# A change to a kernel

A Trainium2 kernel in Tile for eight cores. Each change is traced through the code before it is run; then its result is given, and at the end why.

## The inputs

From the reference program:

~~~python
kernel_name = 'mk_decoder_postln_d1_seqx_r8_2f1f39'
~~~

The reference program's inputs, by name, type and shape, before any split over the cores:

~~~text
x: bfloat16 [16, 64, 512]
ctx_4096: bfloat16 [16, 64, 512]
L0_attn_w_gate: bfloat16 [1376, 512]
L0_attn_w_up: bfloat16 [1376, 512]
L0_attn_w_down: bfloat16 [512, 1376]
L0_xattn_Wq: bfloat16 [512, 512]
L0_xattn_bq: bfloat16 [512]
L0_xattn_Wk: bfloat16 [512, 512]
L0_xattn_bk: bfloat16 [512]
L0_xattn_Wv: bfloat16 [512, 512]
L0_xattn_bv: bfloat16 [512]
L0_xattn_interference: bfloat16 [16, 4, 4]
L0_xattn_amp: bfloat16 [1]
L0_xattn_Wo: bfloat16 [512, 512]
L0_xattn_bo: bfloat16 [512]
L0_ffn_W_base: bfloat16 [512, 512]
L0_ffn_b_base: bfloat16 [512]
L0_ffn_W_router: bfloat16 [8, 512]
L0_ffn_lora_A: bfloat16 [8, 16, 512]
L0_ffn_lora_B: bfloat16 [8, 512, 16]
~~~

## The kernel

This version passes the check below. Lines that stand in the diff are not repeated here, as marked.

~~~python
from concourse import mybir
Alu = mybir.AluOpType
Act = mybir.ActivationFunctionType
AX = mybir.AxisListType
bf = mybir.dt.bfloat16
f16 = mybir.dt.float16
f32 = mybir.dt.float32
u16 = mybir.dt.uint16
CORES = ("core_a", "core_b", "hbm")
I = 1376
IP = 1408
EPS = 1e-5
X = "L0_xattn_"
F = "L0_ffn_"
def input_shard_spec():
    return {"x": (CORES, None, None), "ctx_4096": (CORES, None, None)}
def kernel(tc, ins, outs):
    with (
        tc.sbuf_pool(name="sb", bufs=1) as sb,
        tc.psum_pool(name="ps", bufs=1) as ps,
        tc.manual_schedule(),
    ):
        body(tc, tc.nc, ins, outs, sb, ps)
def body(tc, nc, ins, outs, sb, ps):
    V, S, P, T = nc.vector, nc.scalar, nc.gpsimd, nc.tensor
    x = ins["x"].rearrange("b s h -> (b s) h")
    ctx = ins["ctx_4096"].rearrange("b s h -> (b s) h")
    wg, wu, wd = ins["L0_attn_w_gate"], ins["L0_attn_w_up"], ins["L0_attn_w_down"]
    out = outs[0].rearrange("b s h -> (b s) h")
# ... lines 30 to 38 stand in the diff
        return t
    def const(name, shape, dtype, value, eng=None):
        t = sb.tile(shape, dtype, name=name)
        (eng or V).memset(t[:], value)
        return t
    def keep_warm(tile, n, rhs=None, lhs=None):
        lhs = ones[:, 0:128] if lhs is None else lhs
        for _ in range(n):
            T.matmul(tile[:], lhs, ones[:] if rhs is None else rhs, start=True, stop=True, skip_group_check=True)
    def transpose4(src, tp, chunks=(0, 1, 2, 3)):
# ... lines 49 to 68 stand in the diff
    nc.sync.dma_start(out=wdT[:, 0:10, :], in_=wd[:, 0:1280], transpose=True)
    nc.sync.dma_start(out=wdT[:, 10, :], in_=wd[:, I - 128:I], transpose=True)
# ... lines 71 to 79 stand in the diff
    lb = sb.tile([128, 4, 8, 16], bf, name="lb")
    for c in range(4):
# ... lines 82 to 87 stand in the diff
        pattern=[[-1, 16], [0, 32]], compare_op=Alu.not_equal, fill=1.0, base=0, channel_multiplier=1)
    sel = const("sel", [64, 512], bf, 0.0, P)
    P.affine_select(
# ... lines 91 to 101 stand in the diff
    bdm = sb.tile([128, 32], f32, name="bdm")
    V.tensor_reduce(bdm[:], ident[:].rearrange("p (g j) -> p g j", j=4), axis=AX.X, op=Alu.add)
    bdmx = sb.tile([128, 32, 4], bf, name="bdmx")
    V.tensor_copy(bdmx[:], bdm[:].unsqueeze(2).to_broadcast([128, 32, 4]))
    eye4 = const("eye4", [128, 4, 4], f32, 0.0)
    for j in range(4):
        V.memset(eye4[:, j, j:j + 1], 1.0)
    gains = sb.tile([128, 5], f32, name="gains")
# ... lines 110 to 127 stand in the diff
    ones16 = const("ones16", [128, 128], f16, 1.0)
    junk = sb.tile([128, 512], f16, name="junk")
    sums = sb.tile([128, 1], f32, name="sums")
    def gate(i):
        a, b = blocks[i]
        hp = sc_tile(f"h{i}")
        for k in range(4):
            T.matmul(hp[:, 0:b - a], xT[:, k, :], wgT[i][:, k, :], start=(k == 0), stop=(k == 3))
        S.activation(s16[:, a:b], hp[:, 0:b - a], Act.Silu)
    def keys(i):
        a, b = blocks[i]
        V.tensor_scalar(ab[:, a:b].bitcast(u16), s16[:, a:b].bitcast(u16), 0x7FFF, None, op0=Alu.bitwise_and)
    n_sc = [0]
    def sc1(name):
        n_sc[0] += 1
        return sb.tile([128, 1], f32, name=f"{name}{n_sc[0]}")
    cmps = []
    def step(t, n, kt):
        c = sc1("c")
        cm = sb.tile([128, I], f16, name=f"cmp{n_sc[0]}")
        V.tensor_scalar(cm[:, 0:n], ab[:, 0:n], t[:], -float(n // 2), op0=Alu.is_gt, op1=Alu.add, accum_out=c[:])
        t2 = sc1("t")
        V.scalar_tensor_tensor(t2[:], c[:], kt, t[:], op0=Alu.mult, op1=Alu.add)
        cmps.append(cm)
        return t2
    su = sb.tile([128, I], bf, name="su")
    ub = sb.tile([128, I], bf, name="ub")
    def up(i):
        a, b = blocks[i]
        u = sc_tile(f"u{i}")
        for k in range(4):
            rhs = wuA[:, k, a:b] if i < 2 else wuB[:, k, :]
            T.matmul(u[:, 0:b - a], xT[:, k, :], rhs, start=(k == 0), stop=(k == 3))
# ... lines 161 to 166 stand in the diff
    rv = sb.tile([128, 4, 4], f32, name="rv")
    V.scalar_tensor_tensor(rv[:], apr[:, 0:16].rearrange("p (c m) -> p c m", c=4), asb[:],
                           mask4[:].unsqueeze(1).to_broadcast([128, 4, 4]), op0=Alu.mult, op1=Alu.add)
    ra = sb.tile([128, 4, 4, 4], f32, name="ra")
    V.scalar_tensor_tensor(ra[:], apr[:, 32:96].rearrange("p (c j m) -> p c j m", c=4, j=4), asb[:],
                           eye4[:].unsqueeze(1).to_broadcast([128, 4, 4, 4]), op0=Alu.mult, op1=Alu.add)
    tt = sb.tile([128, 4, 4, 4], bf, name="tt")
    for m in range(4):
        V.tensor_tensor(tt[:, m], ra[:, :, :, m], rv[:, :, m].unsqueeze(2).to_broadcast([128, 4, 4]), op=Alu.mult)
    sm = sb.tile([128, 4, 4, 128], bf, name="sm")
    for m in range(4):
        P.tensor_tensor(sm[:, m].rearrange("p c (g j) -> p c g j", j=4),
                        bdmx[:].unsqueeze(1).to_broadcast([128, 4, 32, 4]),
                        tt[:, m].unsqueeze(2).to_broadcast([128, 4, 32, 4]), op=Alu.mult)
    keys(0)
    t = sc1("t")
    V.tensor_scalar(t[:], sums[:], 0.75 / 512, None, op0=Alu.mult)
    kt0 = sb.tile([128, 2], f32, name="kt0")
# ... lines 185 to 191 stand in the diff
    keep_warm(y1, 2)
    t = step(t, 1024, kt0[:, 1:2])
    kt4 = sb.tile([128, 5], f32, name="kt4")
    V.tensor_scalar(kt4[:], gains[:], t[:], None, op0=Alu.mult)
    gate(2)
    keys(2)
    keep_warm(y1, 3)
    g = sb.tile([128, IP], bf, name="g")
    V.memset(g[:, 1280:1312], 0.0)
    R = sb.tile([128, 4, 128], bf, name="R")
    P.tensor_tensor(R[:].rearrange("p c (g j) -> p c g j", j=4), bdmx[:].unsqueeze(1).to_broadcast([128, 4, 32, 4]),
                    rv[:].unsqueeze(2).to_broadcast([128, 4, 32, 4]), op=Alu.mult)
    ctp = tp_tile("ctp")
    transpose4(cn, ctp)
    ctxT = sb.tile([128, 4, 128], bf, name="ctxT")
    S.copy(ctxT[:].rearrange("p c t -> p (c t)"), ctp[:, 0:512])
    wrTp = tp_tile("wrTp")
    for c in range(4):
        T.transpose(wrTp[:, 8 * c:8 * c + 8], wr[:, 128 * c:128 * (c + 1)], ident[0:8, 0:8])
    wrT = sb.tile([128, 4, 8], bf, name="wrT")
    S.copy(wrT[:].rearrange("p c e -> p (c e)"), wrTp[:, 0:32])
    t = step(t, I, kt4[:, 0:1])
    t = step(t, I, kt4[:, 1:2])
    up(0)
    up(1)
    keep_warm(y1, 2)
    t = step(t, I, kt4[:, 2:3])
    up(2)
    keep_warm(y1, 3, cmps[-1][:, 0:512], ones16[:])
    t = step(t, I, kt4[:, 3:4])
    keep_warm(y1, 3, cmps[-1][:, 0:512], ones16[:])
    t = step(t, I, kt4[:, 4:5])
    keep_warm(y1, 3, cmps[-1][:, 0:512], ones16[:])
    vbd = [const(f"vbd{b}", [128, 16, 2, 2, 9], bf, 0.0, P) for b in range(2)]
# ... lines 226 to 250 stand in the diff
        mv = sb.tile([128, 2], f32, name=f"mv{name}")
        V.bn_aggr(mv[:], st[:])
        ve = sb.tile([128, 1], f32, name=f"ve{name}")
        if eps is None:
            V.tensor_scalar(ve[:], mv[:, 1:2], EPS, None, op0=Alu.add)
        else:
            V.tensor_tensor(ve[:], mv[:, 1:2], eps[:], op=Alu.add)
# ... lines 258 to 268 stand in the diff
        T.matmul(kp[:, 128 * c:128 * (c + 1)], bias[:, 0, 128 * c:128 * (c + 1)], ones[:, 0:128], start=True, stop=False)
        for k in range(4):
# ... lines 271 to 474 stand in the diff
    V.max(m8[:], lgc[:])
    ld = sb.tile([128, 8], f32, name="ld")
    V.tensor_scalar(ld[:], lgc[:], m8[:, 0:1], None, op0=Alu.subtract)
    hhc = sb.tile([128, 128], f32, name="hhc")
# ... lines 479 to 485 stand in the diff
    rden = sb.tile([128, 1], f32, name="rden")
    V.reciprocal(rden[:], den[:])
# ... lines 488 to 509 stand in the diff
~~~

## The check

Each version is built for the chip and then run in the instruction-level simulator with its race detector on. The run must end, and the outputs must be finite and agree with the reference within bounds. A version can fail by a data race, a semaphore race, a deadlock, NaN or inf, wrong values, a read of memory that it has not written, or a refusal by the build. The simulator fills memory that was never written with NaN and refuses most reads of bytes that still belong to an earlier tile. Tile gives a tile its slot at its first write; tiles of one tag take their slots in the order in which the code first writes them, while other ready work may be reordered; a deadlock over slots is found when the kernel is built.

## Change 1, to the kernel above

~~~diff
--- before.py
+++ after.py
@@ -30,9 +30,13 @@
     def mm_tile(name):
         return ps.tile([128, 512], f32, name=name, tag="mm", bufs=2)
     def sc_tile(name):
-        return ps.tile([128, 512], f32, name=name, tag="sc", bufs=4)
+        return ps.tile([128, 512], f32, name=name, tag="sc", bufs=3)
+    def uu_tile(name):
+        return ps.tile([128, 512], f32, name=name, tag="uu", bufs=2)
+    def ut_tile(name):
+        return ps.tile([128, 1024], bf, name=name, tag="uu", bufs=2)
     def tp_tile(name):
-        return ps.tile([128, 1024], bf, name=name, tag="tp", bufs=2)
+        return ps.tile([128, 1024], bf, name=name, tag="tp", bufs=1)
     def t_load(name, src, shape, q=None):
         t = sb.tile(shape, bf, name=name)
         (q or nc.sync).dma_start(out=t[:], in_=src, transpose=True)
@@ -49,20 +53,23 @@
         for c in chunks:
             T.transpose(tp[:, 128 * c:128 * (c + 1)], src[:, 128 * c:128 * (c + 1)], ident[:])
     blocks = ((0, 512), (512, 1024), (1024, I))
-    wgT = [t_load("wgT0", wg[0:512, :], [128, 4, 512], S)]
+    wgT = []
+    inter = sb.tile([64, 4], bf, name="inter")
+    nc.sync.dma_start(out=inter[:], in_=ins[X + "interference"].rearrange("h i j -> (h i) j"))
+    wgT = [t_load(f"wgT{i}", wg[a:b, :], [128, 4, b - a]) for i, (a, b) in enumerate(blocks)]
     xn = sb.tile([128, 512], bf, name="xn")
-    nc.sync.dma_start(out=xn[:], in_=x)
-    wgT += [t_load(f"wgT{i}", wg[a:b, :], [128, 4, b - a]) for i, (a, b) in list(enumerate(blocks))[1:]]
+    S.dma_start(out=xn[:], in_=x)
+    inter16 = sb.tile([16, 16], bf, name="inter16")
+    S.dma_start(out=inter16[:], in_=ins[X + "interference"].rearrange("h i j -> h (i j)"))
+    amp = sb.tile([1, 1], bf, name="amp")
+    P.dma_start(out=amp[:], in_=ins[X + "amp"][:].unsqueeze(0))
     scr = const("scr", [128, 8], f32, 0.0)
     ones = const("ones", [128, 512], bf, 1.0)
     S.activation(scr[:, 0:1], scr[:, 1:2], Act.Silu)
-    inter = sb.tile([64, 4], bf, name="inter")
-    S.dma_start(out=inter[:], in_=ins[X + "interference"].rearrange("h i j -> (h i) j"))
-    inter16 = sb.tile([16, 16], bf, name="inter16")
-    S.dma_start(out=inter16[:], in_=ins[X + "interference"].rearrange("h i j -> h (i j)"))
-    amp = sb.tile([1, 1], bf, name="amp")
-    S.dma_start(out=amp[:], in_=ins[X + "amp"][:].unsqueeze(0))
     bias = const("bias", [128, 4, 512], bf, 0.0)
+    rk = const("rk", [128, 512], bf, 0.0)
+    cn = sb.tile([128, 512], bf, name="cn")
+    wr = sb.tile([8, 512], bf, name="wr")
     wuA = t_load("wuA", wu[0:1024, :], [128, 4, 1024])
     wuB = t_load("wuB", wu[1024:I, :], [128, 4, I - 1024])
     wdT = sb.tile([128, 11, 512], bf, name="wdT")
@@ -71,9 +78,6 @@
     wkT = t_load("wkT", ins[X + "Wk"][:, :], [128, 4, 512])
     wqT = t_load("wqT", ins[X + "Wq"][:, :], [128, 4, 512])
     wvT = t_load("wvT", ins[X + "Wv"][:, :], [128, 4, 512])
-    rk = sb.tile([128, 512], bf, name="rk")
-    nc.sync.dma_start(out=bias[0:1, 2, :], in_=ins[X + "bv"][:].unsqueeze(0))
-    nc.sync.dma_start(out=bias[0:1, 3, :], in_=ins[X + "bo"][:].unsqueeze(0))
     woT = t_load("woT", ins[X + "Wo"][:, :], [128, 4, 512])
     wbT = t_load("wbT", ins[F + "W_base"][:, :], [128, 4, 512])
     aT = t_load("aT", ins[F + "lora_A"].rearrange("e r d -> (e r) d"), [128, 4, 128])
@@ -82,6 +86,7 @@
         nc.sync.dma_start(out=lb[:, c], in_=ins[F + "lora_B"][:, 128 * c:128 * (c + 1), :].rearrange("e p r -> p e r"))
     ident = const("ident", [128, 128], bf, 0.0, P)
     P.affine_select(ident[:], ident[:], pattern=[[-1, 128]], compare_op=Alu.not_equal, fill=1.0, base=0, channel_multiplier=1)
+    P.dma_start(out=cn[:], in_=ctx)
     selh = const("selh", [16, 512], bf, 0.0, P)
     P.affine_select(
         selh[:].rearrange("p (c d) -> p c d", c=16), selh[:].rearrange("p (c d) -> p c d", c=16),
@@ -91,11 +96,9 @@
         sel[:].rearrange("p (c d i) -> p c d i", c=16, d=8), sel[:].rearrange("p (c d i) -> p c d i", c=16, d=8),
         pattern=[[-4, 16], [0, 8], [-1, 4]], compare_op=Alu.not_equal, fill=1.0, base=0, channel_multiplier=1)
     mhalf = const("mhalf", [128, 1], f32, -0.5, P)
-    cn = sb.tile([128, 512], bf, name="cn")
-    wr = sb.tile([8, 512], bf, name="wr")
-    P.dma_start(out=bias[0:1, 0, :], in_=ins[X + "bk"][:].unsqueeze(0))
-    P.dma_start(out=bias[0:1, 1, :], in_=ins[X + "bq"][:].unsqueeze(0))
-    P.dma_start(out=cn[:], in_=ctx)
+    for i, n in enumerate(("bk", "bq", "bv", "bo")):
+        P.dma_start(out=bias[0:1, i, :], in_=ins[X + n][:].unsqueeze(0))
+    P.dma_start(out=rk[0:1, :], in_=ins[F + "b_base"][:].unsqueeze(0))
     P.dma_start(out=wr[:], in_=ins[F + "W_router"][:, :])
     mask4 = sb.tile([128, 4], f32, name="mask4")
     V.tensor_reduce(mask4[:], ident[:].rearrange("p (g j) -> p j g", j=4), axis=AX.X, op=Alu.add)
@@ -110,18 +113,12 @@
     for i, gain in enumerate((1.0, 0.75, 0.6, 0.5, 0.4)):
         V.memset(gains[:, i:i + 1], gain / 590.0)
     y1 = mm_tile("y1")
-    keep_warm(y1, 6)
+    keep_warm(y1, 4)
     xtp = tp_tile("xtp")
     transpose4(xn, xtp)
     xT = sb.tile([128, 4, 128], bf, name="xT")
     V.tensor_copy(xT[:].rearrange("p c t -> p (c t)"), xtp[:, 0:512])
-    apr = sc_tile("apr")
-    for c in range(4):
-        T.matmul(apr[:, 32 + 16 * c:48 + 16 * c], selh[:, 128 * c:128 * (c + 1)], inter16[:], start=True, stop=True)
-    for c in range(4):
-        T.matmul(apr[:, 4 * c:4 * c + 4], sel[:, 128 * c:128 * (c + 1)], inter[:], start=True, stop=True)
-    T.matmul(apr[:, 16:17], ones[0:1, 0:128], amp[:], start=True, stop=True)
-    keep_warm(y1, 1)
+    keep_warm(y1, 3)
     s16 = sb.tile([128, I], f16, name="s16")
     ab = sb.tile([128, I], f16, name="ab")
     cmp = sb.tile([128, I], f16, name="cmp")
@@ -161,6 +158,13 @@
         S.copy(ub[:, a:b], u[:, 0:b - a])
         P.tensor_tensor(su[:, a:b], s16[:, a:b], ub[:, a:b], op=Alu.mult)
     gate(0)
+    apr = sc_tile("apr")
+    for c in range(4):
+        T.matmul(apr[:, 32 + 16 * c:48 + 16 * c], selh[:, 128 * c:128 * (c + 1)], inter16[:], start=True, stop=True)
+    for c in range(4):
+        T.matmul(apr[:, 4 * c:4 * c + 4], sel[:, 128 * c:128 * (c + 1)], inter[:], start=True, stop=True)
+    T.matmul(apr[:, 16:17], ones[0:1, 0:128], amp[:], start=True, stop=True)
+    keep_warm(y1, 2)
     S.activation(junk[:], s16[:, 0:512], Act.Abs, accum_out=sums[:])
     asb = sb.tile([128, 1], f32, name="asb")
     V.tensor_scalar(asb[:], apr[:, 16:17], 0.1, None, op0=Alu.mult)
@@ -185,7 +189,6 @@
     V.tensor_scalar(kt0[:, 0:1], sums[:], 0.75 / 512 / 220.0, None, op0=Alu.mult)
     V.tensor_scalar(kt0[:, 1:2], sums[:], 0.75 / 512 / 440.0, None, op0=Alu.mult)
     t = step(t, 512, kt0[:, 0:1])
-    keep_warm(y1, 3)
     t = step(t, 512, kt0[:, 0:1])
     gate(1)
     keys(1)
@@ -226,25 +229,30 @@
     for b in range(2):
         P.memset(vbd[b][0:64, :, :, 0, 8:9], 1.0)
         P.memset(vbd[b][64:128, :, :, 1, 8:9], 1.0)
-    P.memset(rk[:], 0.0)
-    nc.sync.dma_start(out=rk[1:2, :], in_=ins[F + "b_base"][:].unsqueeze(0))
-    ms = const("ms", [128, 128], bf, 0.0, P)
+    msm = const("msm", [128, 128], bf, 0.0, P)
+    mss = const("mss", [128, 128], bf, 0.0, P)
+    rw = const("rw", [128, 512], bf, 0.0, P)
+    sel2 = const("sel2", [128, 8, 2, 64], bf, 0.0, P)
+    P.affine_select(
+        sel2[:].rearrange("p n j k -> p (n j) k"), sel2[:].rearrange("p n j k -> p (n j) k"),
+        pattern=[[-1, 16], [0, 64]], compare_op=Alu.not_equal, fill=1.0, base=0, channel_multiplier=1)
+    mxq = [const(f"mxq{c}", [128, 128], bf, 0.0, P) for c in range(4)]
     for a, b, o in ((0, 512, 0), (512, 1024, 512), (1024, 1280, 1024), (1280, I, 1312)):
         V.tensor_scalar(cmp[:, a:b], ab[:, a:b], t[:], None, op0=Alu.is_gt)
         V.tensor_tensor(g[:, o:o + b - a], cmp[:, a:b], su[:, a:b], op=Alu.mult)
-    gT = sb.tile([128, 11, 128], bf, name="gT")
+    gT = [sb.tile([128, 4, 128], bf, name=f"gT{q}") for q in range(3)]
     for q in range(3):
         lo, hi = 4 * q, min(4 * q + 4, 11)
-        tp = tp_tile(f"gtp{q}")
+        tp = ut_tile(f"gtp{q}")
         for c in range(lo, hi):
             T.transpose(tp[:, 128 * (c - lo):128 * (c - lo + 1)], g[:, 128 * c:128 * (c + 1)], ident[:])
-        S.copy(gT[:, lo:hi, :].rearrange("p c t -> p (c t)"), tp[:, 0:128 * (hi - lo)])
+        S.copy(gT[q][:, 0:hi - lo, :].rearrange("p c t -> p (c t)"), tp[:, 0:128 * (hi - lo)])
         if q < 2:
             keep_warm(y1, 2)
     S.activation(scr[:, 2:3], scr[:, 1:2], Act.Exp)
     T.matmul(y1[:], ident[:], xn[:], start=True, stop=False, skip_group_check=True)
     for c in range(11):
-        T.matmul(y1[:], gT[:, c, :], wdT[:, c, :], start=False, stop=(c == 10), skip_group_check=True)
+        T.matmul(y1[:], gT[c // 4][:, c % 4, :], wdT[:, c, :], start=False, stop=(c == 10), skip_group_check=True)
     def stats(y, name, eps):
         st = sb.tile([128, 6], f32, name=f"st{name}")
         V.bn_stats(st[:], y[:])
@@ -258,11 +266,21 @@
         rs = sb.tile([128, 1], f32, name=f"rs{name}")
         P.tensor_tensor(rs[:], ve[:], mhalf[:], op=Alu.pow)
         return mv, ve, rs
-    def apply(y, dst, mv, rs, name, cut):
+    def apply(y, mv, rs, name):
         nb = sb.tile([128, 1], f32, name=f"nb{name}")
-        V.tensor_scalar(nb[:], mv[:, 0:1], rs[:], -1.0, op0=Alu.mult, op1=Alu.mult)
-        V.tensor_scalar(dst[:, 0:cut], y[:, 0:cut], mv[:, 0:1], rs[:], op0=Alu.subtract, op1=Alu.mult)
-        S.activation(dst[:, cut:512], y[:, cut:512], Act.Identity, bias=nb[:], scale=rs[:])
+        P.tensor_scalar(nb[:], mv[:, 0:1], rs[:], -1.0, op0=Alu.mult, op1=Alu.mult)
+        da, db = (sb.tile([128, 256], bf, name=f"x{name}{h}") for h in "ab")
+        V.tensor_scalar(da[:], y[:, 0:256], mv[:, 0:1], rs[:], op0=Alu.subtract, op1=Alu.mult)
+        S.activation(db[:], y[:, 256:512], Act.Identity, bias=nb[:], scale=rs[:])
+        return da, db
+    def transpose_halves(da, db, tp):
+        for c in range(4):
+            T.transpose(tp[:, 128 * c:128 * (c + 1)], (da, da, db, db)[c][:, 128 * (c % 2):128 * (c % 2) + 128], ident[:])
+    def evac_halves(tp, name):
+        ta, tb = (sb.tile([128, 2, 128], bf, name=f"{name}{h}") for h in "ab")
+        V.tensor_copy(ta[:].rearrange("p c t -> p (c t)"), tp[:, 0:256])
+        S.copy(tb[:].rearrange("p c t -> p (c t)"), tp[:, 256:512])
+        return [ta[:, 0, :], ta[:, 1, :], tb[:, 0, :], tb[:, 1, :]]
     mv1, ve1, rs1 = stats(y1, "1", None)
     kp = sc_tile("kp")
     for c in range(4):
@@ -271,204 +289,199 @@
             T.matmul(kp[:, 128 * c:128 * (c + 1)], wkT[:, k, 128 * c:128 * (c + 1)], ctxT[:, k, :], start=False, stop=(k == 3))
     kpre = sb.tile([128, 4, 128], bf, name="kpre")
     S.copy(kpre[:].rearrange("p c k -> p (c k)"), kp[:])
-    x1 = sb.tile([128, 512], bf, name="x1")
-    apply(y1, x1, mv1, rs1, "1", 256)
-    k4 = sb.tile([128, 4, 4, 128], bf, name="k4")
-    def k4_mm(c):
-        k4p = sc_tile(f"k4p{c}")
+    x1a, x1b = apply(y1, mv1, rs1, "1")
+    k4 = [sb.tile([128, 2, 4, 64], bf, name=f"k4{c}") for c in range(4)]
+    def k4_mm(c, tile):
         for m in range(4):
-            T.matmul(k4p[:, 128 * m:128 * (m + 1)], sm[:, m, c, :], kpre[:, c, :], start=True, stop=True)
-        return k4p
+            T.matmul(tile[:, 128 * m:128 * (m + 1)], sm[:, m, c, :], kpre[:, c, :], start=True, stop=True)
+        return tile
     def k4_evac(c, k4p, on_act):
-        dst, src = k4[:, :, c, :], k4p[:].rearrange("p (m k) -> p m k", m=4)
+        dst, src = k4[c][:].rearrange("p b m k -> p m b k"), k4p[:].rearrange("p (m b k) -> p m b k", m=4, b=2)
         S.copy(dst, src) if on_act else V.tensor_copy(dst, src)
-    k4p0, k4p1 = k4_mm(0), k4_mm(1)
+    k4p0, k4p1 = k4_mm(0, sc_tile("k4p0")), k4_mm(1, sc_tile("k4p1"))
     x1p = tp_tile("x1p")
-    transpose4(x1, x1p)
-    x1T = sb.tile([128, 4, 128], bf, name="x1T")
-    xd = x1T[:].rearrange("p c t -> p (c t)")
-    V.tensor_copy(xd[:, 0:256], x1p[:, 0:256])
-    S.copy(xd[:, 256:512], x1p[:, 256:512])
+    transpose_halves(x1a, x1b, x1p)
+    x1T = evac_halves(x1p, "x1T")
     k4_evac(0, k4p0, True)
-    k4_evac(1, k4p1, False)
-    qp = mm_tile("qp")
-    qT = sb.tile([128, 4, 128], bf, name="qT")
-    qd = qT[:].rearrange("p c t -> p (c t)")
-    def q_mm(c):
-        T.matmul(qp[:, 128 * c:128 * (c + 1)], bias[:, 1, 128 * c:128 * (c + 1)], ones[:, 0:128], start=True, stop=False)
-        for k in range(4):
-            T.matmul(qp[:, 128 * c:128 * (c + 1)], wqT[:, k, 128 * c:128 * (c + 1)], x1T[:, k, :], start=False, stop=(k == 3))
-    for c in range(4):
-        q_mm(c)
-    V.tensor_copy(qd[:, 0:256], qp[:, 0:256])
-    S.copy(qd[:, 256:512], qp[:, 256:512])
-    k4p2, k4p3 = k4_mm(2), k4_mm(3)
-    osb = sb.tile([128, 512], bf, name="osb")
-    oT = sb.tile([128, 4, 128], bf, name="oT")
-    pT = [sb.tile([128, 4, 128], bf, name=f"pT{i}") for i in range(8)]
-    scs, mxs, pb, avs, tps = {}, {}, {}, {}, {}
-    def scores(cp, rs_):
-        for r in rs_:
-            scs[4 * cp + r] = sc_tile(f"sc{cp}{r}")
+    k4_evac(1, k4p1, True)
+    qT = {}
+    def q_pair(h, on_act):
+        qp = mm_tile(f"qp{h}")
         for c2 in range(2):
-            c = 2 * cp + c2
+            c = 2 * h + c2
+            o = qp[:, 128 * c2:128 * (c2 + 1)]
+            T.matmul(o, bias[:, 1, 128 * c:128 * (c + 1)], ones[:, 0:128], start=True, stop=False)
+            for k in range(4):
+                T.matmul(o, wqT[:, k, 128 * c:128 * (c + 1)], x1T[k], start=False, stop=(k == 3))
+        t_ = sb.tile([128, 2, 128], bf, name=f"qT{h}")
+        d = t_[:].rearrange("p c t -> p (c t)")
+        S.copy(d, qp[:, 0:256]) if on_act else V.tensor_copy(d, qp[:, 0:256])
+        qT[2 * h], qT[2 * h + 1] = t_[:, 0, :], t_[:, 1, :]
+    q_pair(0, False)
+    pT, mxT, avs, osb, oT = {}, {}, {}, {}, {}
+    def score_max(c):
+        for rr in range(2):
+            sc = sc_tile(f"sc{c}{rr}")
             for b in range(2):
-                for r in rs_:
+                for r2 in range(2):
+                    r = 2 * rr + r2
                     pr = slice(32 * r, 32 * r + 32)
-                    T.matmul(
-                        scs[4 * cp + r][64 * b:64 * b + 64, 256 * c2:256 * c2 + 256],
-                        qT[pr, c, 64 * b:64 * b + 64], k4[pr, :, c, 64 * b:64 * b + 64],
-                        start=(c2 == 0), stop=False, skip_group_check=True, tile_position=(32 * r, 64 * b))
-    def maxes(i):
-        mxs[i] = sb.tile([128, 8], bf, name=f"mx{i}")
-        V.tensor_reduce(mxs[i][:], scs[i][:].rearrange("p (s k) -> p s k", k=64), axis=AX.X, op=Alu.max, negate=True)
-    def subexp(i):
-        T.matmul(scs[i][:], ident[:], mxs[i][:].unsqueeze(2).to_broadcast([128, 8, 64]), start=False, stop=True, skip_group_check=True)
-        pb[i] = sb.tile([128, 512], bf, name=f"p{i}")
-        S.activation(pb[i][:], scs[i][:], Act.Exp, scale=8.0 ** -0.5)
-    def ptrans(i):
-        tps[i] = tp_tile(f"ptp{i}")
-        transpose4(pb[i], tps[i])
-    def pevac(i):
-        d = pT[i][:].rearrange("p i t -> p (i t)")
-        V.tensor_copy(d[:, 0:256], tps[i][:, 0:256])
-        S.copy(d[:, 256:512], tps[i][:, 256:512])
-    def av_mm(i):
-        cp, r = divmod(i, 4)
-        if r == 0:
-            avs[cp] = mm_tile(f"av{cp}")
-        for c2 in range(2):
+                    T.matmul(sc[64 * b:64 * b + 64, 256 * r2:256 * r2 + 256], qT[c][pr, 64 * b:64 * b + 64],
+                             k4[c][pr, b].rearrange("p m k -> p (m k)"), start=(r2 == 0), stop=(r2 == 1),
+                             skip_group_check=True, tile_position=(32 * r, 64 * b))
+            V.tensor_reduce(mxq[c][:, 8 * rr:8 * rr + 8], sc[:].rearrange("p (s k) -> p s k", k=64), axis=AX.X, op=Alu.max, negate=True)
+    def max_t(c):
+        tp = tp_tile(f"mxp{c}")
+        T.transpose(tp[:, 0:128], mxq[c][:], ident[:])
+        mxT[c] = sb.tile([128, 128], bf, name=f"mxT{c}")
+        S.copy(mxT[c][:], tp[:, 0:128])
+    def exps(c):
+        pT[c] = []
+        us = [uu_tile(f"u{c}{rr}") for rr in range(2)]
+        for rr in range(2):
+            for n in range(4):
+                T.matmul(us[rr][:, 128 * n:128 * (n + 1)], sel2[:, 4 * rr + n].rearrange("p j k -> p (j k)"), mxT[c][:],
+                         start=(n == 0), stop=False, skip_group_check=True)
+        for rr in range(2):
             for mp in range(2):
-                h = 4 * c2 + r
+                for b in range(2):
+                    for r2 in range(2):
+                        r = 2 * rr + r2
+                        pr = slice(32 * r, 32 * r + 32)
+                        o = 256 * r2 + 128 * mp + 64 * b
+                        T.matmul(us[rr][:, o:o + 64], k4[c][pr, b, 2 * mp:2 * mp + 2].rearrange("p m k -> p (m k)"),
+                                 qT[c][pr, 64 * b:64 * b + 64], start=False, stop=(mp == 1 and b == 1), skip_group_check=True,
+                                 tile_position=(32 * r, 0))
+            p = sb.tile([128, 2, 2, 2, 64], bf, name=f"p{c}{rr}")
+            S.activation(p[:].rearrange("p r m b q -> p (r m b q)"), us[rr][:], Act.Exp, scale=8.0 ** -0.5)
+            pT[c].append(p)
+    def av_mm(c):
+        avs[c] = mm_tile(f"av{c}")
+        for r in range(4):
+            for mp in range(2):
                 for b in range(2):
                     T.matmul(
-                        avs[cp][64 * b:64 * b + 64, 36 * h + 18 * mp:36 * h + 18 * mp + 18],
-                        pT[i][:, 2 * c2 + mp, 64 * b:64 * b + 64],
-                        vbd[b][:, 8 * cp + h, mp].rearrange("p j d -> p (j d)"), start=True, stop=True)
-    def normalise(cp):
-        avv = avs[cp][:, 0:288].rearrange("p (h m d) -> p h m d", h=8, m=4)
-        ri = sb.tile([128, 8, 4], f32, name=f"ri{cp}")
+                        avs[c][64 * b:64 * b + 64, 36 * r + 18 * mp:36 * r + 18 * mp + 18],
+                        pT[c][r // 2][:, r % 2, mp, b, :],
+                        vbd[b][:, 4 * c + r, mp].rearrange("p j d -> p (j d)"), start=True, stop=True)
+    def normalise(c):
+        avv = avs[c][:, 0:144].rearrange("p (h m d) -> p h m d", h=4, m=4)
+        ri = sb.tile([128, 4, 4], f32, name=f"ri{c}")
         V.reciprocal(ri[:], avv[:, :, :, 8])
-        V.tensor_tensor(
-            osb[:, 256 * cp:256 * (cp + 1)].rearrange("p (h d m) -> p h m d", h=8, d=8),
-            avv[:, :, :, 0:8], ri[:].unsqueeze(3).to_broadcast([128, 8, 4, 8]), op=Alu.mult)
-    def o_trans(cp):
-        tp = tp_tile(f"otp{cp}")
-        transpose4(osb, tp, (2 * cp, 2 * cp + 1))
-        S.copy(oT[:, 2 * cp:2 * cp + 2, :].rearrange("p c t -> p (c t)"), tp[:, 256 * cp:256 * cp + 256])
+        osb[c] = sb.tile([128, 128], bf, name=f"osb{c}")
+        V.tensor_tensor(osb[c][:].rearrange("p (h d m) -> p h m d", h=4, d=8),
+                        avv[:, :, :, 0:8], ri[:].unsqueeze(3).to_broadcast([128, 4, 4, 8]), op=Alu.mult)
+    def o_trans(c):
+        tp = tp_tile(f"otp{c}")
+        T.transpose(tp[:, 0:128], osb[c][:], ident[:])
+        oT[c] = sb.tile([128, 128], bf, name=f"oT{c}")
+        S.copy(oT[c][:], tp[:, 0:128])
+    def o_proj(c):
+        T.matmul(y2[:], oT[c][:], woT[:, c, :], start=False, stop=(c == 3), skip_group_check=True)
     vT = sb.tile([128, 4, 2, 64], bf, name="vT")
     vps = {}
-    def v_pre(c):
-        if c == 0:
-            vps[0] = mm_tile("vps")
-        T.matmul(vps[0][:, 128 * c:128 * (c + 1)], bias[:, 2, 128 * c:128 * (c + 1)], ones[:, 0:128], start=True, stop=False)
-        for k in range(4):
-            T.matmul(vps[0][:, 128 * c:128 * (c + 1)], wvT[:, k, 128 * c:128 * (c + 1)], ctxT[:, k, :], start=False, stop=(k == 3))
-    def v_copy():
+    def v_pre():
+        vps[0] = mm_tile("vps")
+        for c in range(4):
+            T.matmul(vps[0][:, 128 * c:128 * (c + 1)], bias[:, 2, 128 * c:128 * (c + 1)], ones[:, 0:128], start=True, stop=False)
+            for k in range(4):
+                T.matmul(vps[0][:, 128 * c:128 * (c + 1)], wvT[:, k, 128 * c:128 * (c + 1)], ctxT[:, k, :], start=False, stop=(k == 3))
         S.copy(vT[:].rearrange("p c b k -> p (c b k)"), vps[0][:])
     def v_mix(b):
         vps[1 + b] = mm_tile(f"vp{b}")
         for c in range(4):
             for j in range(2):
                 T.matmul(vps[1 + b][64 * j:64 * j + 64, 128 * c:128 * (c + 1)], vT[:, c, b, :], R[:, c, :], start=True, stop=True)
-    def v_out(b, j):
-        pj = slice(64 * j, 64 * (j + 1))
-        src = vps[1 + b][pj, :].rearrange("p (h d n j) -> p h n j d", h=16, d=8, n=2, j=2)[:, :, :, j, :]
-        if j:
-            V.tensor_copy(vbd[b][pj, :, :, j, 0:8], src)
-        else:
+    def v_out(b):
+        for j in range(2):
+            pj = slice(64 * j, 64 * (j + 1))
+            src = vps[1 + b][pj, :].rearrange("p (h d n j) -> p h n j d", h=16, d=8, n=2, j=2)[:, :, :, j, :]
             S.copy(vbd[b][pj, :, :, j, 0:8], src)
-    scores(0, (0, 1, 2, 3))
-    y2 = lbT = None
+    score_max(0)
+    q_pair(1, True)
+    k4p2, k4p3 = k4_mm(2, uu_tile("k4p2")), k4_mm(3, uu_tile("k4p3"))
+    k4_evac(2, k4p2, True)
+    k4_evac(3, k4p3, True)
+    score_max(1)
+    max_t(0)
+    v_pre()
+    exps(0)
+    v_mix(0)
+    v_mix(1)
+    v_out(0)
+    score_max(2)
+    max_t(1)
+    exps(1)
+    v_out(1)
+    score_max(3)
+    max_t(2)
+    av_mm(0)
+    exps(2)
+    normalise(0)
+    y2 = sc_tile("y2")
+    T.matmul(y2[:, 0:256], ident[:], x1a[:], start=True, stop=False, skip_group_check=True)
+    T.matmul(y2[:, 256:512], ident[:], x1b[:], start=False, stop=False, skip_group_check=True)
+    T.matmul(y2[:], ones[:, 0:128], bias[:, 3, :], start=False, stop=False, skip_group_check=True)
+    max_t(3)
+    av_mm(1)
+    exps(3)
+    normalise(1)
+    o_trans(0)
+    o_proj(0)
+    av_mm(2)
+    normalise(2)
+    o_trans(1)
+    o_proj(1)
     a1b = sb.tile([128, 128], f32, name="a1b")
     w1b = sb.tile([128, 8], f32, name="w1b")
-    for s in range(12):
-        if s < 8:
-            maxes(s)
-        if s == 0:
-            k4_evac(2, k4p2, True)
-            k4_evac(3, k4p3, True)
-            v_pre(0)
-            v_pre(1)
-        if 1 <= s <= 8:
-            subexp(s - 1)
-        if s == 1:
-            v_pre(2)
-            v_pre(3)
-            v_copy()
-        if s == 3:
-            scores(1, (0, 1))
-        if s == 5:
-            scores(1, (2, 3))
-        if 2 <= s <= 9:
-            ptrans(s - 2)
-        if 3 <= s <= 10:
-            pevac(s - 3)
-        if s == 2:
-            v_mix(0)
-            v_mix(1)
-        if s in (3, 4):
-            v_out(s - 3, 0)
-            v_out(s - 3, 1)
-        if s == 5:
-            av_mm(0)
-            av_mm(1)
-        if s >= 6 and s - 4 < 8:
-            av_mm(s - 4)
-        if s == 8:
-            normalise(0)
-        if s == 9:
-            o_trans(0)
-            y2 = sc_tile("y2")
-            T.matmul(y2[:], ident[:], x1[:], start=True, stop=False, skip_group_check=True)
-            T.matmul(y2[:], ones[:, 0:128], bias[:, 3, :], start=False, stop=False, skip_group_check=True)
-        if s == 10:
-            for c in range(2):
-                T.matmul(y2[:], oT[:, c, :], woT[:, c, :], start=False, stop=False, skip_group_check=True)
-    normalise(1)
     ar = sc_tile("ar")
     for k in range(4):
         T.matmul(ar[:, 0:128], ones[:, 0:128], aT[:, k, :], start=(k == 0), stop=(k == 3))
     for k in range(4):
         T.matmul(ar[:, 128:136], ones[:, 0:128], wrT[:, k, :], start=(k == 0), stop=(k == 3))
+    av_mm(3)
+    normalise(3)
+    o_trans(2)
+    o_proj(2)
+    lbTp = ut_tile("lbTp")
+    for c in range(4):
+        T.transpose(lbTp[:, 128 * c:128 * (c + 1)], lb[:, c].rearrange("p e r -> p (e r)"), ident[:])
+    o_trans(3)
+    wbs = sc_tile("wbs")
+    T.matmul(wbs[:], ones[:, 0:128], wbT[:, 0, :], start=True, stop=False)
+    o_proj(3)
+    yba, ybb = (sb.tile([128, 256], bf, name=f"yb{h}") for h in "ab")
+    S.copy(ybb[:], y2[:, 256:512])
+    V.tensor_copy(yba[:], y2[:, 0:256])
     V.tensor_copy(a1b[:], ar[:, 0:128])
     V.tensor_copy(w1b[:], ar[:, 128:136])
-    o_trans(1)
-    wbs = sc_tile("wbs")
-    T.matmul(wbs[:], ones[:, 0:128], wbT[:, 0, :], start=True, stop=False)
-    for c in range(2, 4):
-        T.matmul(y2[:], oT[:, c, :], woT[:, c, :], start=False, stop=(c == 3), skip_group_check=True)
-    for k in range(1, 4):
-        T.matmul(wbs[:], ones[:, 0:128], wbT[:, k, :], start=False, stop=(k == 3))
-    yb = sb.tile([128, 512], bf, name="yb")
-    S.copy(yb[:, 256:512], y2[:, 256:512])
-    V.tensor_copy(yb[:, 0:256], y2[:, 0:256])
+    for k in range(1, 3):
+        T.matmul(wbs[:], ones[:, 0:128], wbT[:, k, :], start=False, stop=False)
     x2p = tp_tile("x2p")
-    transpose4(yb, x2p, (2, 3, 0, 1))
-    lbTp = tp_tile("lbTp")
-    for c in range(4):
-        T.transpose(lbTp[:, 128 * c:128 * (c + 1)], lb[:, c].rearrange("p e r -> p (e r)"), ident[:])
-    x2T = sb.tile([128, 4, 128], bf, name="x2T")
-    S.copy(x2T[:].rearrange("p c t -> p (c t)"), x2p[:, 0:512])
+    transpose_halves(yba, ybb, x2p)
+    x2T = evac_halves(x2p, "x2T")
+    T.matmul(wbs[:], ones[:, 0:128], wbT[:, 3, :], start=False, stop=True)
     mv2, ve2, rs2 = stats(y2, "2", None)
-    P.tensor_tensor(ms[:, 1:2], ve2[:], rs2[:], op=Alu.mult)
+    P.tensor_tensor(mss[:, 0:1], ve2[:], rs2[:], op=Alu.mult)
     nm2 = sb.tile([128, 1], f32, name="nm2")
     V.tensor_scalar(nm2[:], mv2[:, 0:1], -1.0, None, op0=Alu.mult)
-    V.tensor_copy(ms[:, 0:1], nm2[:])
+    V.tensor_copy(msm[:, 0:1], nm2[:])
     e2 = sb.tile([128, 1], f32, name="e2")
     V.tensor_scalar(e2[:], ve2[:], EPS, None, op0=Alu.mult)
-    S.copy(rk[0:1, :], wbs[0:1, :])
+    S.copy(rw[0:1, :], wbs[0:1, :])
     lbT = sb.tile([128, 512], bf, name="lbT")
+    S.mul(lbT[:], lbTp[:, 0:512], 2.0)
     lg = sc_tile("lg")
     for c in range(4):
-        T.matmul(lg[:, 0:8], x2T[:, c, :], wrT[:, c, :], start=(c == 0), stop=(c == 3))
+        T.matmul(lg[:, 0:8], x2T[c], wrT[:, c, :], start=(c == 0), stop=(c == 3))
     hh = mm_tile("hh")
     for c in range(4):
-        T.matmul(hh[:, 0:128], x2T[:, c, :], aT[:, c, :], start=(c == 0), stop=(c == 3))
+        T.matmul(hh[:, 0:128], x2T[c], aT[:, c, :], start=(c == 0), stop=(c == 3))
     z = mm_tile("z")
-    T.matmul(z[:], ident[:], yb[:], start=True, stop=False, skip_group_check=True)
-    for c in range(4):
-        T.matmul(z[:], x2T[:, c, :], wbT[:, c, :], start=False, stop=False, skip_group_check=True)
+    T.matmul(z[:, 0:256], ident[:], yba[:], start=True, stop=False, skip_group_check=True)
+    T.matmul(z[:, 256:512], ident[:], ybb[:], start=False, stop=False, skip_group_check=True)
+    for c in range(4):
+        T.matmul(z[:], x2T[c], wbT[:, c, :], start=False, stop=False, skip_group_check=True)
     lgc = sb.tile([128, 8], f32, name="lgc")
     V.scalar_tensor_tensor(lgc[:], w1b[:], nm2[:], lg[:, 0:8], op0=Alu.mult, op1=Alu.add)
     m8 = sb.tile([128, 8], f32, name="m8")
@@ -479,7 +492,6 @@
     V.scalar_tensor_tensor(hhc[:], a1b[:], nm2[:], hh[:, 0:128], op0=Alu.mult, op1=Alu.add)
     ex = sb.tile([128, 8], f32, name="ex")
     S.activation(ex[:], ld[:], Act.Exp, scale=rs2[:])
-    S.mul(lbT[:], lbTp[:, 0:512], 2.0)
     wun = sb.tile([128, 8], f32, name="wun")
     den = sb.tile([128, 1], f32, name="den")
     V.scalar_tensor_tensor(wun[:], lgc[:], m8[:, 1:2], ex[:], op0=Alu.is_ge, op1=Alu.mult, accum_out=den[:])
@@ -488,22 +500,27 @@
     hw = sb.tile([128, 128], bf, name="hw")
     V.scalar_tensor_tensor(hw[:].rearrange("p (e r) -> p e r", r=16), hhc[:].rearrange("p (e r) -> p e r", r=16), rden[:],
                            wun[:].unsqueeze(2).to_broadcast([128, 8, 16]), op0=Alu.mult, op1=Alu.mult)
-    msp = tp_tile("msp")
-    T.transpose(msp[:, 0:128], ms[:], ident[:])
-    msT = sb.tile([128, 128], bf, name="msT")
-    S.copy(msT[:], msp[:, 0:128])
+    msp = ut_tile("msp")
+    T.transpose(msp[:, 0:128], msm[:], ident[:])
+    T.transpose(msp[:, 128:256], mss[:], ident[:])
+    msT = sb.tile([128, 256], bf, name="msT")
+    S.copy(msT[:], msp[:, 0:256])
+    T.matmul(z[:], msT[:, 0:128], rw[:], start=False, stop=False, skip_group_check=True)
+    T.matmul(z[:], msT[:, 128:256], rk[:], start=False, stop=False, skip_group_check=True)
     hwTp = tp_tile("hwTp")
     T.transpose(hwTp[:, 0:128], hw[:], ident[:])
     hwT = sb.tile([128, 128], bf, name="hwT")
     V.tensor_copy(hwT[:], hwTp[:, 0:128])
-    T.matmul(z[:], msT[:], rk[:], start=False, stop=False, skip_group_check=True)
     T.matmul(z[:], hwT[:], lbT[:], start=False, stop=True, skip_group_check=True)
     mv3, ve3, rs3 = stats(z, "3", e2)
-    x3 = sb.tile([128, 512], bf, name="x3")
-    apply(z, x3, mv3, rs3, "3", 288)
-    every = sb.tile([128, 8, 512], bf, name="every")
-    with tc.collective(replica_groups=[list(range(8))], shared_outs=[every[:]], sems=1) as cc:
-        (recv,) = cc.sems
-        cc.remote_dma_broadcast_einops(every[:], x3[:], remote_sem=recv, repeat="R p f -> S p R f")
-        cc.wait_inc(recv, 16, acquire=[every[:]])
-    nc.sync.dma_start(out=out.rearrange("(r p) f -> p r f", p=128), in_=every[:])
+    x3a, x3b = apply(z, mv3, rs3, "3")
+    ea, eb = (sb.tile([128, 8, 256], bf, name=f"every{h}") for h in "ab")
+    o3 = out.rearrange("(r p) f -> p r f", p=128)
+    with tc.collective(replica_groups=[list(range(8))], shared_outs=[ea[:], eb[:]], sems=2) as cc:
+        ra_, rb_ = cc.sems
+        cc.remote_dma_broadcast_einops(ea[:], x3a[:], remote_sem=ra_, repeat="R p f -> S p R f")
+        cc.remote_dma_broadcast_einops(eb[:], x3b[:], remote_sem=rb_, repeat="R p f -> S p R f")
+        cc.wait_inc(ra_, 16, acquire=[ea[:]])
+        cc.wait_inc(rb_, 16, acquire=[eb[:]])
+    nc.sync.dma_start(out=o3[:, :, 0:256], in_=ea[:])
+    nc.scalar.dma_start(out=o3[:, :, 256:512], in_=eb[:])
~~~

### Trace

1. The hunks, in order.
- Pools: tag "sc" goes 4 to 3 and "tp" 2 to 1. A new tag "uu" has bufs 2, shared by `uu_tile` and `ut_tile`.
- Loads: all `wgT` transposes move to sync. `inter`, `xn`, `inter16`, `amp`, `cn`, the bias rows and `rk` change queue or place.
- `apr` is written after `gate(0)`, and the `keep_warm` counts change.
- Constants: `ms` becomes `msm` and `mss`, and `rw`, `sel2` and `mxq` are new. `gT` becomes three tiles.
- `apply` and the transposes work on halves. `k4` becomes four tiles [128,2,4,64].
- Attention is rewritten: `score_max`, `max_t`, `exps`, then `av_mm`, `normalise`, `o_trans` and `o_proj` per `c`.
- Tail: `yb` is in halves, `rw`/`rk` carry row 0, and there are two broadcasts with two semaphores and two output DMAs.

2. PSUM space. A [128,512] f32 tile and a [128,1024] bf16 tile each take 2 KiB, one bank. mm 2 + sc 3 + uu 2 + tp 1 = 8, and there are 8 banks, so it fits exactly.

3. Can three "sc" slots block? The order is h0, apr, h1, h2, u0, u1, u2, kp, k4p0, k4p1, sc00 to sc31, y2, ar, wbs, lg. h2 needs h0, freed by its Silu. u0 needs apr, read by `asb`, `rv` and `ra` before `up(0)`. Late on, y2, ar and wbs hold all three. lg needs ar, freed by `V.tensor_copy(w1b[:], ar[:, 128:136])`. That copy waits on ar alone, behind `yba`, which waits on `o_proj(3)`; both matmul sets stand before lg on TensorE. No cycle.

4. The other tags.
- "mm": qp0 sits beside y1; qp1 takes y1's slot after `apply`; vps follows qp0, vp0 follows qp1, and vp1 follows vps, freed by the copy to `vT`. av0 needs vp0 (`v_out(0)`) and av1 needs vp1 (`v_out(1)`), both earlier in the code. hh and z follow av2 and av3.
- "uu": k4p2 and k4p3 are evacuated by ScalarE before u00 and u01. u10 needs the Exp of u00. lbTp and msp follow u30 and u31.
- "tp": with one slot, each tile is evacuated before the next is written. For mxp1 the evacuation of mxp0 stands ahead of `exps(0)` on ScalarE.
The drawn order has no cycle.

5. Startup writers. `rk` is memset whole, then row 0 is loaded. `bias` is memset, then its four rows are loaded. `mss` and `msm` are zeroed and column 0 is written, so row 0 of each transpose carries std and -mean, matching `rk` and `rw` row 0. `rw` row 0 comes from `wbs` after its k=3 matmul. All bytes have writers.

6. Index check of the maxima. `sc` column 256*r2 + 64*m + k gives s = 4*r2+m, so `mxq` column 8*rr+4*r2+m = 4r+m. `sel2[:, 4*rr+n]` selects row 2*(4*rr+n)+j. With n = 2*r2+mp this is 8rr+4r2+2mp+j = 4r+m. For c=0, rr=1, n=3, j=1 the row is 15, i.e. r=3, m=3. Columns 16 to 127 of `mxq` are zeroed. The indices agree.

7. Written bits. In `score_max`, for b=0, r2=0 has start set and clears the bank over partitions 0-63; r2=1 has start clear and writes columns 256:512, whose bits are clear, so it overwrites. In `exps`, n=0 clears, n=1 to 3 overwrite, and the K=32 products add. `y2` and `z` start on columns 0:256 and the second half overwrites. In `av_mm` every matmul starts, but none accumulates later. Values are sound if the writes happen one after another.

8. Do they? The new score lines are `T.matmul(sc[64 * b:64 * b + 64, 256 * r2:256 * r2 + 256], ...` with `tile_position=(32 * r, 64 * b)`. First trip, c=0, rr=0, b=0: r=0 runs at rows 0-31 into sc00 partitions 0-63, columns 0:256. Next, r=1 runs at rows 32-63 into the same partitions and same bank, columns 256:512. These are different row tiles on one bank and the same two quadrants. The last trip, c=3, rr=1, b=1, has r=2 and r=3 into partitions 64-127 of sc31 in the same way.

9. Is anything ordering that pair? Both are TensorE instructions with no semaphore between them; no instruction of another engine stands between. The Trainium skill's PSUM page says different row tiles cannot access the same bank at the same time, leaves that synchronisation to software, and reports the collision error or wrong sums; four or more columns raise the error, and these have 256. The TensorE page says row-tiled matmuls start about 4 ns apart and overlap, so queue order does not separate them. The removed code used `scs[4 * cp + r]`, one tile per row group, so row tiles never met in a bank. Tile gives two TensorE instructions queue order only, which is not enough across row tiles. The suspicion stands.

10. The same in `exps`. Loop mp, b, r2: `us[rr]` receives `o = 256 * r2 + 128 * mp + 64 * b` with `tile_position=(32 * r, 0)`. mp=0, b=0 gives r=0 at columns 0:64 and r=1 at 256:320, then r=0 again at 64:128. All write 128 partitions of one bank, alternating row tiles 0 and 32. This repeats the conflict eight times per `us` tile. The `sel2` matmuls use all 128 rows, so they do not themselves form a row tile pair.

11. Remaining places. `av_mm`: `4 * c + r` equals the old `8 * cp + h`, and 36r+18mp ends at 144. `osb[c]` and `woT[:, c, :]` agree. `qT[2]` and `qT[3]` exist before `score_max(2)`. `P.tensor_scalar` for `nb` uses SBUF only. The VectorE and ScalarE reads of one tp bank in `evac_halves` are serialised by Tile's bank tracking. `gT[c // 4][:, c % 4, :]` at c=10 reads `gT[2]` index 2, written since hi-lo is 3. The two broadcasts have their own buffers and semaphores, each waited for 16, and the output halves are disjoint.

12. Weighing. Slots, indices, written bits and first writers close. The one fault is the pair of row tiles writing one bank without order, met first in `score_max(0)` and again in `exps`. It appears on every schedule, since the pairs are adjacent on TensorE. What stays open is whether the simulator models overlap of row tiles; if it runs matmuls strictly in queue order, the values come out right. The forecast is a PSUM bank conflict.

Verdict before the run: it fails with a data race (chance of passing: 40 in 100).

### Result

The version failed with a data race.

~~~text
concourse.bass_interp.WorkerRaceCondition: Worker process crashed during simulation: 1 (exit code 1), 2 (exit code 1), 3 (exit code 1), 4 (exit code 1), 5 (exit code 1), 6 (exit code 1), 7 (exit code 1), 8 (exit code 1)
Worker 1 raised bass_rust.PsumBankConflict: PSUM bank conflict (core 0): PE WRITE(sc00_517) and the earlier PE WRITE(sc00_517) both use PSUM bank 5, partitions 0-31, and nothing orders them: the earlier instruction is PE instruction #280 and engine PE is only synchronized with PE instructions through #278. PSUM collision: two Tensor Engine matmuls from different row tiles (stationary operands at SBUF partitions 0 and 32, tiling mode 32x64) write the same PSUM bank quadrant (partitions 0-63 and 0-63) without ordering. The PE array runs different row tiles of one tiling mode concurrently; on trn [cut]
Prior Instruction I-518 :  PE Matmult wait:S[Activation_88]>=18 out=[dt.float32@sc00_517_set:[[512, 64], [1, 256]]] in=[dt.bfloat16@k40_478_set:[[512, 32], [1, 256]], dt.bfloat16@qT0_514_set:[[256, 32], [1, 64]]] start_tensor_calc=True stop_tensor_calc=False tile_size=(32, 64) tile_position=(0, 0) ldweights=False  layer=timed_kernel
Current Instruction I-519 :  PE Matmult out=[dt.float32@sc00_517_set+256:[[512, 64], [1, 256]]] in=[dt.bfloat16@k40_478_set+16384:[[512, 32], [1, 256]], dt.bfloat16@qT0_514_set+8192:[[256, 32], [1, 64]]] start_tensor_calc=False stop_tensor_calc=True tile_size=(32, 64) tile_position=(32, 0) ldweights=False  layer=timed_kernel
Prior Instruction Traceback:
File "kernel.py", line 23, in kernel
body(tc, tc.nc, ins, outs, sb, ps)
File "kernel.py", line 400, in body
score_max(0)
File "kernel.py", line 329, in score_max
T.matmul(sc[64 * b:64 * b + 64, 256 * r2:256 * r2 + 256], qT[c][pr, 64 * b:64 * b + 64],
~~~

## Trying a fix

Steps 8 to 10 found this fault. I-518 and I-519 are the r=0 and r=1 matmuls into sc00_517, bank 5, at row tiles 0 and 32. A repair can give each row tile its own bank, or put a wait or an explicit drain between them, in `score_max` and likewise in `exps`.

~~~diff
--- before.py
+++ after.py
@@ -321,14 +321,12 @@
     pT, mxT, avs, osb, oT = {}, {}, {}, {}, {}
     def score_max(c):
-        for rr in range(2):
-            sc = sc_tile(f"sc{c}{rr}")
+        for r in range(4):
+            sc = sc_tile(f"sc{c}{r}")
+            pr = slice(32 * r, 32 * r + 32)
             for b in range(2):
-                for r2 in range(2):
-                    r = 2 * rr + r2
-                    pr = slice(32 * r, 32 * r + 32)
-                    T.matmul(sc[64 * b:64 * b + 64, 256 * r2:256 * r2 + 256], qT[c][pr, 64 * b:64 * b + 64],
-                             k4[c][pr, b].rearrange("p m k -> p (m k)"), start=(r2 == 0), stop=(r2 == 1),
-                             skip_group_check=True, tile_position=(32 * r, 64 * b))
-            V.tensor_reduce(mxq[c][:, 8 * rr:8 * rr + 8], sc[:].rearrange("p (s k) -> p s k", k=64), axis=AX.X, op=Alu.max, negate=True)
+                T.matmul(sc[64 * b:64 * b + 64, 0:256], qT[c][pr, 64 * b:64 * b + 64],
+                         k4[c][pr, b].rearrange("p m k -> p (m k)"), start=True, stop=True,
+                         skip_group_check=True, tile_position=(32 * r, 64 * b))
+            V.tensor_reduce(mxq[c][:, 4 * r:4 * r + 4], sc[:, 0:256].rearrange("p (s k) -> p s k", k=64), axis=AX.X, op=Alu.max, negate=True)
     def max_t(c):
         tp = tp_tile(f"mxp{c}")
@@ -338,21 +336,18 @@
     def exps(c):
         pT[c] = []
-        us = [uu_tile(f"u{c}{rr}") for rr in range(2)]
-        for rr in range(2):
-            for n in range(4):
-                T.matmul(us[rr][:, 128 * n:128 * (n + 1)], sel2[:, 4 * rr + n].rearrange("p j k -> p (j k)"), mxT[c][:],
+        for r in range(4):
+            us = uu_tile(f"u{c}{r}")
+            pr = slice(32 * r, 32 * r + 32)
+            for n in range(2):
+                T.matmul(us[:, 128 * n:128 * (n + 1)], sel2[:, 2 * r + n].rearrange("p j k -> p (j k)"), mxT[c][:],
                          start=(n == 0), stop=False, skip_group_check=True)
-        for rr in range(2):
             for mp in range(2):
                 for b in range(2):
-                    for r2 in range(2):
-                        r = 2 * rr + r2
-                        pr = slice(32 * r, 32 * r + 32)
-                        o = 256 * r2 + 128 * mp + 64 * b
-                        T.matmul(us[rr][:, o:o + 64], k4[c][pr, b, 2 * mp:2 * mp + 2].rearrange("p m k -> p (m k)"),
-                                 qT[c][pr, 64 * b:64 * b + 64], start=False, stop=(mp == 1 and b == 1), skip_group_check=True,
-                                 tile_position=(32 * r, 0))
-            p = sb.tile([128, 2, 2, 2, 64], bf, name=f"p{c}{rr}")
-            S.activation(p[:].rearrange("p r m b q -> p (r m b q)"), us[rr][:], Act.Exp, scale=8.0 ** -0.5)
+                    o = 128 * mp + 64 * b
+                    T.matmul(us[:, o:o + 64], k4[c][pr, b, 2 * mp:2 * mp + 2].rearrange("p m k -> p (m k)"),
+                             qT[c][pr, 64 * b:64 * b + 64], start=False, stop=(mp == 1 and b == 1), skip_group_check=True,
+                             tile_position=(32 * r, 0))
+            p = sb.tile([128, 2, 2, 64], bf, name=f"p{c}{r}")
+            S.activation(p[:].rearrange("p m b q -> p (m b q)"), us[:, 0:256], Act.Exp, scale=8.0 ** -0.5)
             pT[c].append(p)
     def av_mm(c):
@@ -363,5 +358,5 @@
                     T.matmul(
                         avs[c][64 * b:64 * b + 64, 36 * r + 18 * mp:36 * r + 18 * mp + 18],
-                        pT[c][r // 2][:, r % 2, mp, b, :],
+                        pT[c][r][:, mp, b, :],
                         vbd[b][:, 4 * c + r, mp].rearrange("p j d -> p (j d)"), start=True, stop=True)
     def normalise(c):
~~~

Each `sc` and `us` tile now meets one row tile, and a slot changes hands only after the reduce or the Exp that read it. PSUM stays at 8 banks. Four tiles per `c` rotate through three `sc` or two `uu` slots; every release depends only on earlier code, so no deadlock is expected. Left open are the full-array `sel2` matmul beside a 32-row tile in one bank, and a later fault in the tail that the first one hid. Chance of passing: 79 in 100.

The patched version passed the check.

The run confirms that one row tile per PSUM tile satisfies the detector in `score_max` and `exps`, that it accepts the full-array `sel2` matmul beside a 32-row tile in one bank, and that four tiles per `c` fit the slots; the patched version was not run on a chip. It cures the fault. It gives up bank packing: 16 reduces and 16 Exps over 256 columns replace 8 of each over 512, and within `exps` the third and fourth tiles wait for an earlier Exp. The `exps` hunk was not tested alone.

## Why change 1 failed

The deciding rule is in the Trainium skill's PSUM page: different row tiles may not access one bank at once, and software must order them. Before the change `scs[4 * cp + r]` gave each row group its own tile, so no two row tiles wrote one bank without order.

A run on a chip would go wrong: the skill reports the collision error at four or more fp32 columns per matmul, and those in `score_max` write 256.

The trace in hindsight. Step 8 decided it by running the first trip to r=0 and r=1; step 9 supplied the rule.

One count in step 10 is false: "This repeats the conflict eight times per `us` tile". Each `us` tile gets 2 (mp) x 2 (b) x 2 (r2) = 8 row-tiled matmuls, alternating r, hence seven adjacent pairs of differing row tiles. For rr=1 the row tiles are 64 and 96, beyond the "0 and 32" quoted there.

Step 1 is loose where it says that all `wgT` transposes move to sync. Only `wgT0` moves, from the ScalarE queue; the other two were already on sync. The verdict does not rest on this.

Step 12's doubt whether the simulator models row tiles is settled: it reports them. The failing run stopped in `score_max(0)` and did not reach `exps`; the patched version removes the pairing in both.

To carry over. When a change repacks row-tiled matmuls into fewer PSUM tiles, list for each bank the row offsets of its `tile_position` values. Two different offsets of one tiling mode on the same quadrants, with only TensorE queue order between them, can collide even at disjoint columns.
